# A change to a kernel

A Trainium2 kernel in raw Bass. Each change is traced through the code before it is run; then its result is given, and at the end why.

## The inputs

From the reference program:

~~~python
kernel_name = 'mk_conv_preact_d4_conv_nchw8_r2_9cd7cc'
~~~

The reference program's inputs, by name, type and shape:

~~~text
x: float32 [16, 8, 256, 256]
L1_conv_ln_gamma: float32 [128]
L1_conv_ln_beta: float32 [128]
L1_conv_in_proj_w: float32 [512, 128]
L1_conv_conv_w: float32 [256, 1, 4]
L1_conv_conv_b: float32 [256]
L1_conv_x_proj_w: float32 [72, 256]
L1_conv_dt_proj_w: float32 [256, 8]
L1_conv_dt_proj_b: float32 [256]
L1_conv_A_log: float32 [256, 32]
L1_conv_D: float32 [256]
L1_conv_out_proj_w: float32 [128, 256]
L2_conv_weight: float32 [8, 8, 3, 3]
L2_conv_bias: float32 [8]
L3_conv_weight: float32 [8, 8, 3, 3]
L3_conv_bias: float32 [8]
~~~

## The kernel

This version passes the check below. Parts that the changes do not touch are left out, as marked.

~~~python
from contextlib import ExitStack
import concourse.bass as bass
from concourse import mybir
F32 = mybir.dt.float32
BF16 = mybir.dt.bfloat16
ALU = mybir.AluOpType
ACT = mybir.ActivationFunctionType
P = 128
B, C, H, W = 16, 8, 256, 256
R = 4
TH, TW = H // R, W // R
L = TH * TW
BAND = H // (P // C)
NB = H // BAND
BANDS = BAND // R
T = 512
NC = L // T
TROWS = T // TW
CB = T // W
DI = 256
NH = DI // P
S = 32
DTR = 8
TAPS = 4
PAD = TAPS - 1
XR = 2 * S + DTR
ER = 2 * 3 * C
BORDER = -2.0
EPS = 1e-5
RING = 2
AHEAD = 4
C_GROUP, C_RING = 2, 4
A_RING = 3
LAG = 3
GS = 5
LOG_EXP = "natural_log_exp_and_others"
CENTER, VAR, OUT = 0, 1, 5
X_AT, Z_AT = ((4, 6, 7, 8), (9, 10, 11, 12)), ((13,), (14,))
XPROJ, DT_AT = (17, 18), ((20,), (22,))
SKIP, GATE, STORE_X2 = 2, 3, OUT + 1
SCALE, LAYER_NORM, BASE = VAR - 1, VAR + 2, 8
SILU, SPLIT_REST, SPLIT_MID, SPLIT_LO, STORE_C = 15, 18, 20, 20, 19
SPLUS_IN, SOFTPLUS, SUM_DT, DT_X, NEXT_G1 = (21, 22), 23, (23, 25), (26, 28), 30
PLACES = ((15, 16, 19, 21), (23, 24, 25, 26), (28, 30, S + 2, S + 2))
CONV_AT = {}
# ... lines 46 to 49 left out
MEAN_AT = {"joint": (0, 23), "z1": (3, 29), "x1": (6, 24)}
VAR_AT = {"joint": (0, 26), "z1": (4, 0), "x1": (6, 26)}
DIL_SLOTS = (6, 8, 10, 12, 14, 16, 19)
PADDED_AT = ((0, 29), (4, 4))
LOAD_Z = (0, STORE_X2 + 1)
# ... lines 55 to 57 left out
NORMS = {"raw_first": (RAW, RAW + 1), "x1_first": (X1, X1 + 1), "joint": (RAW, Z0 + 1), "z1": (Z1, Z1 + 1),
         "x1": (X1, X1 + 1), "z0_last": (Z0, Z0 + 1), "z1_last": (Z1, Z1 + 1)}
def tensor_extras(c, s):
    at_state = {("center", c): [CENTER], ("var", c): [VAR], ("out", c): [OUT, OUT], ("xproj", c): XPROJ}
    for half in range(NH):
        at_state["x", c, half] = X_AT[half]
        at_state["z", c, half] = Z_AT[half]
        at_state["dt", c, half] = DT_AT[half]
    work = [(part, use) for use, states in at_state.items() for part, at in enumerate(states) if at == s]
    for (n, k), states in CONV_AT.items():
        work += [(part, ("conv", n, k)) for part, at in enumerate(states) if at == c * S + s]
    for name in MEAN_AT:
        if MEAN_AT[name] == (c, s):
            work.append((0, ("gn_mean", name)))
        if VAR_AT[name] == (c, s):
            work.append((0, ("gn_var", name)))
    return work
def n_parts(use):
    return {"x": TAPS, "conv": 4, "conv_last": 4, "out": NH, "out_last": NH, "xproj": NH}.get(use[0], 1)
def bank_of(use):
    return 0 if use[0] in ("center", "var", "x", "z", "xproj", "dt") else 1
FIRST_USES = [("gn_mean", "raw_first"), ("gn_var", "raw_first"), ("gn_mean", "x1_first"), ("gn_var", "x1_first"),
              ("center", -1), ("var", -1), ("x", -1, 0), ("x", -1, 1), ("z", -1, 0), ("z", -1, 1), ("xproj", -1),
              ("dt", -1, 0), ("dt", -1, 1)]
BODY_USES = [use for c in range(NC) for s in range(S) for part, use in tensor_extras(c, s)
             if part == n_parts(use) - 1]
LAST_USES = ([("out_last", 0), ("gn_mean", "z0_last"), ("gn_var", "z0_last")] + [("conv_last", 0, k) for k in range(NC)]
             + [("gn_mean", "z1_last"), ("gn_var", "z1_last")] + [("conv_last", 1, k) for k in range(NC)])
BY_BANK = [[[use for use in uses if bank_of(use) == bank] for uses in (FIRST_USES, BODY_USES, LAST_USES)]
           for bank in range(2)]
def build(nc, x, scan_w, conv_w, const, out):
    x1_dram = nc.dram_tensor("x1_dram", (C, TH, R, R, TW), F32, kind="Internal").ap()
    x2_dram = nc.dram_tensor("x2_dram", (TH, P, TW), F32, kind="Internal").ap()
    c_dram = nc.dram_tensor("c_dram", (2, S, T), F32, kind="Internal").ap()
    with ExitStack() as ctx:
        def sb(name, shape, dt=F32):
            return ctx.enter_context(nc.sbuf_tensor(name, shape, dt))
        def ps(name, shape):
            return ctx.enter_context(nc.psum_tensor(name, shape, F32))
        def sem(name):
            return ctx.enter_context(nc.semaphore(name))
        center_m = sb("center_m", [P, P])
        mean_m = sb("mean_m", [P, P])
        ident = sb("ident", [P, P])
        group_m = sb("group_m", [P, P])
        group_z = sb("group_z", [P, P])
        halo_keep = sb("halo_keep", [P, 4])
        select = sb("select", [3 * S, S * P], BF16)
        w_x = sb("w_x", [P, TAPS, DI])
        w_z = sb("w_z", [P, DI])
        w_xp = sb("w_xp", [P, NH, XR])
        w_dt = sb("w_dt", [2 * S + DTR, DI])
        w_out = sb("w_out", [P, NH, P])
        conv_bias = sb("conv_bias", [P, NH])
        dt_bias = sb("dt_bias", [P, NH])
        d_skip = sb("d_skip", [P, NH])
        a_neg = sb("a_neg", [P, NH * S])
# ... lines 115 to 122 left out
        x1 = sb("x1", [P, L])
# ... lines 124 to 139 left out
        cen = sb("cen", [P, T])
        sq = sb("sq", [P, T])
        rstd = sb("rstd", [P, T])
        xz = sb("xz", [P, 2, NH, T])
        xc = sb("xc", [P, 2, NH, T])
        zs = sb("zs", [P, 2, NH, T])
        dt = sb("dt", [P, 2, NH, T])
        dtx = sb("dtx", [P, 2, NH, T])
        rest = sq[0:S, :]
        parts = sb("parts", [S, 3, T], BF16)
        c_rows = dt_rows = cen
        b_parts = sb("b_parts", [3 * S, 2, T], BF16)
        u_in = sb("u_in", [P, RING, NH, T])
        h = sb("h", [P, RING, NH, T])
        hc = sb("hc", [P, RING, NH, T])
        c_sb = sb("c_sb", [P, C_RING, C_GROUP, T])
        carry = sb("carry", [P, NH, S])
        proj_ps = ps("proj_ps", [P, T])
        side_ps = ps("side_ps", [P, T])
        b_ps = ps("b_ps", [P, T])
        a_ps = ps("a_ps", [P, A_RING, T])
        y_ps = ps("y_ps", [P, NH, T])
        weights_in = sem("weights_in")
# ... lines 163 to 165 left out
        setup_a = sem("setup_a")
# ... lines 167 to 192 left out
        lo_done = sem("part_lo")
        parts_in = sem("parts_moved")
        exp_done = sem("dt_exp")
        ln_done = sem("dt_ln")
        dt_done = sem("dt_done")
        dtx_done = sem("dtx_done")
        b_cast = sem("b_broadcast")
        c_stored = sem("c_rows_stored")
        c_in = [sem(f"c_group_in{r}") for r in range(C_RING)]
        u_made = sem("state_input")
        a_made = sem("decay")
        h_done = sem("h_done")
        kept = sem("carry_kept")
        hc_done = sem("hc_done")
        summed = sem("y_summed")
        skip_done = sem("y_plus_skip")
        gated = sem("y_gated")
        block = ctx.enter_context(nc.Block())
        def used(b, *use):
            first, body, last = BY_BANK[bank_of(use)]
            if use in first:
                return first.index(use) + 1
            if use in last:
                return len(first) + B * len(body) + last.index(use) + 1
            return b * len(body) + len(first) + body.index(use) + 1
        def read(b, *use):
            return used(b, *use) + 1
        def norm_number(b, name):
            if name in ("raw_first", "x1_first"):
                return ("raw_first", "x1_first").index(name)
            if name in ("z0_last", "z1_last"):
                return 2 + 3 * B + ("z0_last", "z1_last").index(name)
            return b * 3 + 2 + ("joint", "z1", "x1").index(name)
        def chunk(b, c, n=1):
            return (b * NC + (c + 1)) * n
        def state(b, c, s, n=1):
            return (b * (NC * S) + (c * S + s + 1 + AHEAD)) * n
        def start_ahead(engine, *semaphores, n=1):
            for semaphore in semaphores:
                engine.sem_inc(semaphore, AHEAD * n)
        def kept_state(b, c, s):
            return b * ((NC - 1) * S) + (c * S + s + 1)
        def behind(c, s, n):
            at = c * S + s - n
            return at // S, at % S
        def a_slot(s_at, half):
            n = s_at * NH + half
            return n % A_RING if n < UNITS - UNITS % A_RING else n - (UNITS - UNITS % A_RING)
        def a_free(b, c, s, half):
            n = (c * S + s) * NH + half
            slot, at = a_slot(c * S + s, half), n - 1
            while a_slot(at % UNITS // NH, at % NH) != slot:
                at -= 1
            return b * UNITS + at + 1 + AHEAD * NH
        def c_loads(b, c, k):
            return ((b * NC + c) * GROUPS + k) // C_RING * 16 + 16
        N_WEIGHTS = 33
        UNITS, GROUPS = NC * S * NH, S // C_GROUP
        SETUP_V = 4 + TAPS + 2 * (9 + 6)
        SETUP_P = 8
        DIL_AT = [4 + 6 * (k + 1) + 1 + (k == BANDS - 1) for k in range(BANDS)]
        DIL = DIL_AT[-1]
        @block.sync
        def _(sp):
            def load(dst, src):
                sp.dma_start(dst, src).then_inc(weights_in, 16)
# ... lines 259 to 282 left out
            for n in range(2):
# ... lines 284 to 286 left out
                load(w_edge[n][ER:ER + 1, :], conv_w[f"bias{n}"])
            sp.dma_start(x1[0:3 * S, :], const["select"]).then_inc(select_in, 16)
            def load_raw(image):
                img = x[bass.ds(image, 1)].rearrange("o c (g r) w -> (o c g) (r w)", r=BAND)
                sp.dma_start(raw[:, 1:BAND + 1, :], img).then_inc(raw_in, 16)
                sp.dma_start(raw[1:P, 0:1, :], img[0:P - 1, (BAND - 1) * W:]).then_inc(raw_in, 16)
                sp.dma_start(raw[0:P - 1, BAND + 1:, :], img[1:P, 0:W]).then_inc(raw_in, 16)
            def store_x1_rows(number, k):
                sp.wait_ge(dil, number * DIL + DIL_AT[k])
                sp.dma_start(x1_dram.rearrange("c (g l) r q w -> l (c g) r (q w)", l=BANDS)[k],
                             vmax[:, :, 0:W]).then_inc(x1_rows_out, 16)
            def load_x1(number):
                sp.wait_ge(x1_rows_out, number * (BANDS * 16) + BANDS * 16)
                for ch in range(C):
                    sp.dma_start(x1[ch * R * R:(ch + 1) * R * R, :].rearrange("p (t w) -> p t w", w=TW),
                                 x1_dram[ch].rearrange("t r q w -> (r q) t w")).then_inc(x1_in, 16)
            def move_parts(b, c):
                sp.wait_ge(lo_done, chunk(b, c + 1))
                for k in range(3):
                    if k == 2:
                        sp.wait_ge(c_stored, chunk(b, c + 1, 16))
                    sp.dma_start(b_parts[k * S:(k + 1) * S, (c + 1) % 2, :], parts[:, k, :]).then_inc(parts_in, 16)
            def store_c(b, c):
                sp.wait_ge(hi_done, chunk(b, c + 1))
                sp.dma_start(c_dram[(c + 1) % 2], c_rows[S:2 * S, :]).then_inc(c_stored, 16)
            def load_c(b, c, k):
                if k >= C_RING:
                    sp.wait_ge(hc_done, state(b, c, (k - C_RING) * C_GROUP + C_GROUP - 1))
                rows = c_dram[(c + k // GROUPS) % 2, k % GROUPS * C_GROUP:(k % GROUPS + 1) * C_GROUP, :]
                sp.dma_start(c_sb[:, k % C_RING], rows.partition_broadcast(P)).then_inc(c_in[k % C_RING], 16)
            def store_x2(b, use):
                c = use[1]
                sp.wait_ge(side_emptied, read(b, *use))
                if c == 1:
                    sp.wait_ge(z_in, b * (BANDS * 16) + BANDS * 16)
                at = (c - 1) % NC
                sp.dma_start(x2_dram[at * TROWS:(at + 1) * TROWS].rearrange("t p w -> p t w"),
                             x2[:, (c + 1) % 2].rearrange("p (t w) -> p t w", w=TW)).then_inc(x2_out, 16)
            def load_z(b):
                sp.wait_ge(x2_out, chunk(b, 0, 16) + 16)
                for k in range(BANDS):
                    sp.dma_start(z[k * C * R:(k + 1) * C * R, :].rearrange("p (g w) -> p g w", g=NB),
                                 z_source(k)).then_inc(z_in, 16)
            def z_source(k):
                return x2_dram.rearrange("t p w -> t (p w)").rearrange("(g l) (m v) -> l m g v", l=BANDS, v=W)[k]
            def load_edge(b, n, k, conv="conv"):
                if k < 2:
                    sp.wait_ge(padded_done, b * 2 + n + 1)
                else:
                    sp.wait_ge(side_filled, used(b, conv, n, k - 2))
                for dw in range(3):
                    sp.dma_start(edge[dw * C:(dw + 1) * C, k % 2, :].rearrange("p (g w) -> p g w", w=W),
                                 padded[P - C * R + R - 1:P:R, CB * k:CB * (k + 1), dw:dw + W]).then_inc(edge_in[k % 2], 16)
                    sp.dma_start(edge[(3 + dw) * C:(4 + dw) * C, k % 2, :].rearrange("p (g w) -> p g w", w=W),
                                 padded[0:C * R:R, CB * k + 2:CB * (k + 1) + 2, dw:dw + W]).then_inc(edge_in[k % 2], 16)
            def store_output(b, image, conv="conv"):
                sp.wait_ge(side_emptied, read(b, conv, 1, NC - 1))
                for k in range(BANDS):
                    for r in range(R):
                        rows = raw[k * C * R + r:(k + 1) * C * R:R, 1:BAND + 1, :]
                        sp.dma_start(out_rows(image, k * R + r), rows).then_inc(stored, 16)
            def out_rows(image, r):
                return out[bass.ds(image, 1)].rearrange("o c (g r) w -> r (o c) g w", r=BAND)[r]
# ... lines 350 to 353 left out
            load_raw(0)
            for k in range(BANDS):
                store_x1_rows(0, k)
            sp.wait_ge(setup_a, 2)
            load_x1(0)
            store_c(0, -1)
            move_parts(0, -1)
            for k in range(C_RING):
                load_c(0, 0, k)
            sp.sem_inc(stored, BAND * 16)
            with sp.Fori(0, B) as b:
                image_ahead, image_behind = sp.snap((b + 1) % B), sp.snap((b + (B - 1)) % B)
                for c in range(NC):
                    for s in range(S):
                        if (c, s) == (0, 0):
                            sp.wait_ge(stored, b * (BAND * 16) + BAND * 16)
                            load_raw(image_ahead)
                        if s == STORE_X2:
                            store_x2(b, ("out", c))
                        if (c, s) == LOAD_Z:
                            load_z(b)
                        if s == STORE_C:
                            store_c(b, c)
                        if s == SPLIT_LO:
                            move_parts(b, c)
                        if s % C_GROUP == C_GROUP - 1:
                            load_c(b, c, s // C_GROUP + C_RING)
                        if s == DIL_SLOTS[-1] and 1 <= c <= BANDS:
                            store_x1_rows(b + 1, c - 1)
                        if (c, s) == X1_LOAD:
                            sp.wait_ge(base_done, chunk(b, NC - 1))
                            load_x1(b + 1)
                        for n in range(2):
                            if (c, s) == PADDED_AT[n]:
                                load_edge(b, n, 0)
                                load_edge(b, n, 1)
                            for k in range(2, NC):
# ... lines 391 to 395 left out
            store_x2(B, ("out_last", 0))
            load_z(B)
            for n in range(2):
                for k in range(NC):
                    load_edge(B, n, k, "conv_last")
            store_output(B, B - 1, "conv_last")
            sp.wait_ge(stored, (B + 2) * BAND * 16)
            for r in range(C_RING):
                sp.wait_ge(c_in[r], c_loads(B, 0, r))
        @block.gpsimd
        def _(pool):
            pool.memset(w_edge[0][:, :], 0.0).then_inc(edge_zero, 1)
            pool.memset(w_edge[1][:, :], 0.0).then_inc(edge_zero, 1)
            pool.memset(raw[:, :, :], 0.0).then_inc(setup_p, 1)
            pool.memset(padded[:, :, :], 0.0).then_inc(setup_p, 1)
            pool.memset(edge[:, :, :], 1.0).then_inc(setup_p, 1)
            pool.memset(z[:, :], 0.0).then_inc(setup_p, 1)
            for nothing in (xc[:, 1], zs[:, 1], x2[:, 1, :], hc[:, :, :, :]):
                pool.memset(nothing, 0.0).then_inc(setup_p, 1)
            def scale_tokens(b, c):
                pool.wait_ge(rstd_done, chunk(b, c + 1))
                pool.tensor_tensor(cen[:, :], cen[:, :], rstd[:, :], ALU.mult).then_inc(scaled, 1)
            def make_base(b, c):
                pool.wait_ge(g1_done, chunk(b, c + 1))
                pool.wait_ge(x2_out, chunk(b, c, 16) + 16)
                at = (c + 1) % NC
                pool.tensor_tensor(x2[:, at % 2], x1[:, at * T:(at + 1) * T], g1[:, :], ALU.add).then_inc(base_done, 1)
            def softplus_sum(b, c, half):
                pool.wait_ge(ln_done, chunk(b, c + 1))
                pool.tensor_tensor(dt[:, (c + 1) % 2, half], xz[:, 0, half], xz[:, 1, half],
                                   ALU.add).then_inc(dt_done, 1)
            def dt_times_x(b, c, half):
                pool.wait_ge(dt_done, chunk(b, c + 1, NH) - (NH - 1 - half))
                pool.wait_ge(silu_done, chunk(b, c + 1))
                at = (c + 1) % 2
                pool.tensor_tensor(dtx[:, at, half], dt[:, at, half], xc[:, at, half], ALU.mult).then_inc(dtx_done, 1)
            pool.wait_ge(g1_done, 1)
            pool.tensor_tensor(x2[:, 0], x1[:, 0:T], g1[:, :], ALU.add).then_inc(base_done, 1)
            scale_tokens(0, -1)
            for half in range(NH):
                softplus_sum(0, -1, half)
            for half in range(NH):
                dt_times_x(0, -1, half)
            start_ahead(pool, hc_done)
            with pool.Fori(0, B) as b:
                for c in range(NC):
                    for s in range(S):
                        if s % C_GROUP == 0:
                            k = s // C_GROUP
                            pool.wait_ge(c_in[k % C_RING], c_loads(b, c, k))
                        pool.wait_ge(h_done, state(b, c, s, NH))
                        pool.wait_ge(summed, state(b, *behind(c, s, RING)))
                        pool.tensor_tensor(hc[:, s % RING], h[:, s % RING],
                                           c_sb[:, s // C_GROUP % C_RING, s % C_GROUP:s % C_GROUP + 1, :].broadcast_to([P, NH, T]),
                                           ALU.mult).then_inc(hc_done, 1)
                        if s == SCALE:
                            scale_tokens(b, c)
                        if s == BASE:
                            make_base(b, c)
                        for half in range(NH):
                            if s == SUM_DT[half]:
                                softplus_sum(b, c, half)
                            if s == DT_X[half]:
                                dt_times_x(b, c, half)
        @block.scalar
        def _(act):
            act.preload_act_table_set(LOG_EXP)
            act.wait_ge(weights_in, N_WEIGHTS * 16)
            act.activation(a_neg[:, :], a_neg[:, :], ACT.Exp).then_inc(setup_a, 1)
            act.wait_ge(select_in, 16)
            act.activation(select[:, :], x1[0:3 * S, :], ACT.Copy).then_inc(setup_a, 1)
            act.wait_ge(setup_v, 1)
            def group_rstd(b, name):
                lo, hi = NORMS[name]
                act.wait_ge(side_filled, used(b, "gn_var", name))
                act.activation(g_log[:, lo:hi], side_ps[:, 0:hi - lo], ACT.Ln, bias=eps_col[:, :]).then_inc(side_emptied, 1)
                act.wait_ge(side_emptied, read(b, "gn_var", name))
                act.activation(g_rstd[:, lo:hi], g_log[:, lo:hi], ACT.Exp, scale=-0.5).then_inc(ga, 1)
            def centered(b, c):
                act.wait_ge(proj_filled, used(b, "center", c))
                act.wait_ge(c_stored, chunk(b, c, 16))
                act.activation(cen[:, :], proj_ps[:, :], ACT.Copy)
                act.activation(sq[:, :], proj_ps[:, :], ACT.Square).then_inc(proj_emptied, 1)
            def token_rstd(b, c):
                act.wait_ge(proj_filled, used(b, "var", c))
                act.activation(rstd[:, :], proj_ps[:, :], ACT.Ln, bias=eps_col[:, :]).then_inc(proj_emptied, 1)
                act.wait_ge(proj_emptied, read(b, "var", c))
                act.activation(rstd[:, :], rstd[:, :], ACT.Exp, scale=-0.5).then_inc(rstd_done, 1)
            def layer_norm(b, c):
                if (c + 1) % NC:
                    act.activation(u_ln[:, 0:PAD], u_ln[:, T:T + PAD], ACT.Copy).then_inc(carry_u, 1)
                else:
                    act.memzero(u_ln[:, 0:PAD]).then_inc(carry_u, 1)
                act.wait_ge(carry_u, chunk(b, c + 1))
                act.wait_ge(scaled, chunk(b, c + 1))
                act.activation(u_ln[:, PAD:], cen[:, :], ACT.Identity, bias=beta[:, :],
                               scale=gamma[:, :]).then_inc(u_done, 1)
            def copy_x(b, c, half):
                act.wait_ge(proj_filled, used(b, "x", c, half))
                act.activation(xz[:, 0, half], proj_ps[:, :], ACT.Identity,
                               bias=conv_bias[:, half:half + 1]).then_inc(proj_emptied, 1)
            def copy_z(b, c, half):
                act.wait_ge(proj_filled, used(b, "z", c, half))
                act.activation(xz[:, 1, half], proj_ps[:, :], ACT.Copy).then_inc(proj_emptied, 1)
            def silus(b, c):
                act.wait_ge(proj_emptied, read(b, "z", c, NH - 1))
                act.activation(xc[:, (c + 1) % 2], xz[:, 0], ACT.Silu)
                act.activation(zs[:, (c + 1) % 2], xz[:, 1], ACT.Silu).then_inc(silu_done, 1)
                act.preload_act_table_set(LOG_EXP)
            def split_hi(b, c):
                act.wait_ge(proj_filled, used(b, "xproj", c))
                act.activation(dt_rows[2 * S:XR, :], proj_ps[2 * S:XR, :], ACT.Copy)
                act.activation(c_rows[S:2 * S, :], proj_ps[S:2 * S, :], ACT.Copy)
                act.activation(parts[:, 0, :], proj_ps[0:S, :], ACT.Copy).then_inc(hi_done, 1)
            def split_mid(b, c):
                act.wait_ge(proj_emptied, read(b, "xproj", c))
                act.activation(parts[:, 1, :], rest[:, :], ACT.Copy).then_inc(mid_done, 1)
            def softplus_in(b, c, half):
                act.wait_ge(proj_filled, used(b, "dt", c, half))
                act.activation(xz[:, 0, half], proj_ps[:, :], ACT.Abs, bias=dt_bias[:, half:half + 1])
                act.activation(xz[:, 1, half], proj_ps[:, :], ACT.Relu,
                               bias=dt_bias[:, half:half + 1]).then_inc(proj_emptied, 1)
            def softplus_log(b, c):
                act.wait_ge(proj_emptied, read(b, "dt", c, NH - 1))
                act.activation(xz[:, 0], xz[:, 0], ACT.Exp, scale=-1.0).then_inc(exp_done, 1)
                act.wait_ge(exp_done, chunk(b, c + 1))
                act.activation(xz[:, 0], xz[:, 0], ACT.Ln, bias=1.0).then_inc(ln_done, 1)
            def make_decay(b, c, s):
                if s == 0:
                    act.wait_ge(dt_done, chunk(b, c, NH))
                for half in range(NH):
                    act.wait_ge(h_done, a_free(b, c, s, half))
                    at = half * S + s
                    act.activation(a_ps[:, a_slot(c * S + s, half)], dt[:, c % 2, half], ACT.Exp,
                                   scale=a_neg[:, at:at + 1]).then_inc(a_made, 1)
            def keep(b, c, s):
                act.wait_ge(h_done, state(b, c, s, NH))
                act.activation(carry[:, :, s:s + 1], h[:, s % RING, :, T - 1:T], ACT.Copy).then_inc(kept, 1)
            group_rstd(0, "raw_first")
            group_rstd(0, "x1_first")
# ... lines 536 to 584 left out
        def _(pe):
            pe.wait_ge(weights_in, N_WEIGHTS * 16)
            pe.wait_ge(setup_v, SETUP_V)
            pe.wait_ge(setup_a, 2)
            pe.wait_ge(setup_p, SETUP_P)
            def take_scratch(b, *use):
                pe.wait_ge(proj_emptied if bank_of(use) == 0 else side_emptied, used(b, *use))
            def group_product(b, name, rhs):
                lo, hi = NORMS[name]
                for n in range(lo, hi):
                    mm = pe.matmul(side_ps[:, n - lo:n - lo + 1], (group_z if n in (Z0, Z1) else group_m)[:, :],
                                   rhs(n), start=True, stop=True, skip_group_check=True)
                mm.then_inc(side_filled, 1)
            def group_mean(b, name):
                pe.wait_ge(gs, norm_number(b, name) * GS + 1)
                take_scratch(b, "gn_mean", name)
                group_product(b, name, lambda n: mv[:, n, 0:1])
            def group_var(b, name):
                pe.wait_ge(gs, norm_number(b, name) * GS + 4)
                take_scratch(b, "gn_var", name)
                group_product(b, name, lambda n: g_var[:, n:n + 1])
            def center(b, c):
                pe.wait_ge(g1_done, chunk(b, c + 1))
                take_scratch(b, "center", c)
                pe.matmul(proj_ps[:, :], center_m[:, :], g1[:, :], start=True, stop=True).then_inc(proj_filled, 1)
            def variance(b, c):
                take_scratch(b, "var", c)
                pe.matmul(proj_ps[:, :], mean_m[:, :], sq[:, :], start=True, stop=True).then_inc(proj_filled, 1)
            def project_x(b, c, half, tap):
                if tap == 0:
                    pe.wait_ge(u_done, chunk(b, c + 1))
                    take_scratch(b, "x", c, half)
                mm = pe.matmul(proj_ps[:, :], w_x[:, tap, half * P:(half + 1) * P], u_ln[:, tap:tap + T],
                               start=(tap == 0), stop=(tap == TAPS - 1), skip_group_check=True)
                if tap == TAPS - 1:
                    mm.then_inc(proj_filled, 1)
            def project_z(b, c, half):
                take_scratch(b, "z", c, half)
                pe.matmul(proj_ps[:, :], w_z[:, half * P:(half + 1) * P], u_ln[:, PAD:],
                          start=True, stop=True).then_inc(proj_filled, 1)
            def x_proj(b, c, half):
                if half == 0:
                    pe.wait_ge(silu_done, chunk(b, c + 1))
                    take_scratch(b, "xproj", c)
                mm = pe.matmul(proj_ps[0:XR, :], w_xp[:, half, :], xc[:, (c + 1) % 2, half],
                               start=(half == 0), stop=(half == NH - 1), skip_group_check=True)
                if half == NH - 1:
                    mm.then_inc(proj_filled, 1)
            def dt_proj(b, c, half):
                pe.wait_ge(hi_done, chunk(b, c + 1))
                take_scratch(b, "dt", c, half)
                pe.matmul(proj_ps[:, :], w_dt[2 * S:XR, half * P:(half + 1) * P], dt_rows[2 * S:XR, :],
                          start=True, stop=True).then_inc(proj_filled, 1)
            def out_proj(b, use, half):
                c = use[1]
                if half == 0:
                    pe.wait_ge(gated, chunk(b, c))
                    take_scratch(b, *use)
                mm = pe.matmul(side_ps[:, :], w_out[:, half, :], xc[:, (c + 1) % 2, half],
                               start=(half == 0), stop=(half == NH - 1), skip_group_check=True)
                if half == NH - 1:
                    mm.then_inc(side_filled, 1)
            def sum_states(b, c, s):
                pe.wait_ge(hc_done, state(b, c, s))
                for half in range(NH):
                    if s == 0:
                        pe.wait_ge(skip_done, chunk(b, c, NH) - (NH - 1 - half))
                    mm = pe.matmul(y_ps[:, half], ident[:, :], hc[:, s % RING, half],
                                   start=(s == 0), stop=(s == S - 1), skip_group_check=True)
                mm.then_inc(summed, 1)
            def convolve(b, use, part):
# ... lines 656 to 663 left out
                else:
                    pe.wait_ge(edge_in[k % 2], b * (NC * 6 * 16) + ((n * NC + k) // 2 + 1) * (6 * 16))
                    pe.matmul(side_ps[:, :], w_edge[n][:, :], edge[0:ER + 1, k % 2, :],
                              start=False, stop=True, skip_group_check=True).then_inc(side_filled, 1)
            def extra(b, part, use):
                name, *at = use
                if name in ("conv", "conv_last"):
                    convolve(b, use, part)
                elif name in ("out", "out_last"):
                    out_proj(b, use, part)
                elif name == "x":
                    project_x(b, *at, part)
                elif name == "xproj":
                    x_proj(b, *at, part)
                else:
                    {"center": center, "var": variance, "z": project_z, "dt": dt_proj,
                     "gn_mean": group_mean, "gn_var": group_var}[name](b, *at)
# ... lines 681 to 683 left out
            for use in FIRST_USES:
                for part in range(n_parts(use)):
                    extra(0, part, use)
            start_ahead(pe, b_cast)
            pe.sem_inc(summed, AHEAD - LAG)
            with pe.Fori(0, B) as b:
                for c in range(NC):
                    pe.wait_ge(parts_in, chunk(b, c, 3 * 16))
                    for s in range(S):
                        sel = select[:, s * P:(s + 1) * P]
                        pe.wait_ge(u_made, state(b, *behind(c, s, 1)))
                        pe.matmul(b_ps[:, :], sel, b_parts[:, c % 2, :], start=True, stop=True).then_inc(b_cast, 1)
                        sum_states(b, *behind(c, s, LAG))
                        for part, use in tensor_extras(c, s):
                            extra(b, part, use)
            for s in range(LAG):
                sum_states(B, *behind(0, s, LAG))
            for use in LAST_USES:
                for part in range(n_parts(use)):
                    extra(B, part, use)
        @block.vector
        def _(dve):
            steps = 0
            def own(ins):
                nonlocal steps
                steps += 1
                ins.then_inc(setup_v, 1)
                dve.wait_ge(setup_v, steps)
            own(dve.memset(eps_col[:, :], EPS))
            dve.wait_ge(weights_in, N_WEIGHTS * 16)
            dve.wait_ge(setup_a, 1)
            own(dve.tensor_scalar(a_neg[:, :], a_neg[:, :], -1.0, None, ALU.mult))
            for k in reversed(range(TAPS)):
# ... lines 717 to 719 left out
            for n in range(2):
                for dw in range(3):
                    for kh in range(3):
# ... lines 723 to 729 left out
                        if kh:
                            own(dve.tensor_tensor(w_main[n][:, dw, :], w_main[n][:, dw, :], cen[:, 0:P], ALU.add))
            def partition_stats(kind, k, src):
                return dve.bn_stats(stats[:, kind, k, :], src)
            def raw_stats(k):
                return partition_stats(RAW, k, raw[:, 1 + 2 * k:3 + 2 * k, :].rearrange("p a w -> p (a w)"))
            def z_stats(kind, k):
                return partition_stats(kind, k, z[:, k * T:(k + 1) * T])
            def x1_stats(k):
                return partition_stats(X1, k, x1[:, k * T:(k + 1) * T])
            def group_local(b, name):
                lo, hi = NORMS[name]
                dve.wait_ge(st, norm_number(b, name) + 1)
                dve.memset(spare[:, :], 0.0)
                for n in range(lo, hi):
                    last = dve.bn_aggr(mv[:, n, :], stats[:, n, :, :])
                last.then_inc(gs, 1)
            def group_deviation(b, name):
                lo, hi = NORMS[name]
                at = norm_number(b, name) * GS
                dve.wait_ge(side_filled, used(b, "gn_mean", name))
                dve.tensor_copy(g_mean[:, lo:hi], side_ps[:, 0:hi - lo]).then_inc(side_emptied, 1)
                dve.wait_ge(side_emptied, read(b, "gn_mean", name))
                dve.tensor_tensor(g_dev[:, lo:hi], mv[:, lo:hi, 0], g_mean[:, lo:hi], ALU.subtract).then_inc(gs, 1)
                dve.wait_ge(gs, at + 2)
                dve.tensor_tensor(g_dev[:, lo:hi], g_dev[:, lo:hi], g_dev[:, lo:hi], ALU.mult).then_inc(gs, 1)
                dve.wait_ge(gs, at + 3)
                dve.tensor_tensor(g_var[:, lo:hi], g_dev[:, lo:hi], mv[:, lo:hi, 1], ALU.add).then_inc(gs, 1)
            def group_shift(b, name):
                lo, hi = NORMS[name]
                dve.wait_ge(ga, norm_number(b, name) + 1)
                dve.scalar_tensor_tensor(out=g_shift[:, lo:hi], in0=g_mean[:, lo:hi], scalar=-1.0,
                                         in1=g_rstd[:, lo:hi], op0=ALU.mult, op1=ALU.mult).then_inc(gs, 1)
                dve.wait_ge(gs, norm_number(b, name) * GS + 5)
            def normed(kind, dst, src):
                return dve.tensor_scalar(dst, src, g_rstd[:, kind:kind + 1], g_shift[:, kind:kind + 1],
                                         ALU.mult, ALU.add)
            def scale_step(number, at, ins):
                ins.then_inc(dil, 1)
                dve.wait_ge(dil, number * DIL + at)
            def halo_scales(number):
                for side in range(2):
                    keep, fill = halo_keep[:, 2 * side:2 * side + 1], halo_keep[:, 2 * side + 1:2 * side + 2]
                    scale_step(number, 1 + 2 * side,
                               dve.tensor_scalar(halo[:, 2 * side:2 * side + 1], keep, g_rstd[:, RAW:RAW + 1], None,
                                                    ALU.mult))
                    scale_step(number, 2 + 2 * side,
                               dve.scalar_tensor_tensor(out=halo[:, 2 * side + 1:2 * side + 2], in0=keep,
                                                           scalar=g_shift[:, RAW:RAW + 1], in1=fill,
                                                           op0=ALU.mult, op1=ALU.add))
# ... lines 780 to 812 left out
            def make_g1(b, c):
                at = (c + 2) % NC
                dve.wait_ge(proj_filled, used(b, "center", c))
                dve.wait_ge(base_done, chunk(b, c + 1))
                normed(X1, g1[:, :], x1[:, at * T:(at + 1) * T]).then_inc(g1_done, 1)
            def pad(b, n):
                normed(Z0 + n, padded[:, 1:NB + 1, 1:W + 1].rearrange("p g (w q) -> p g q w", q=R),
                       z[:, :].rearrange("p (g q w) -> p g q w", g=NB, q=R)).then_inc(padded_done, 1)
            def add_conv(b, use):
                _, n, k = use
                dve.wait_ge(side_filled, used(b, *use))
                block_z = z[:, k * T:(k + 1) * T].rearrange("p (g q w) -> p g q w", g=CB, q=R)
                block_o = raw[:, 1 + CB * k:1 + CB * (k + 1), :].rearrange("p g (w q) -> p g q w", q=R)
                dve.tensor_tensor(block_o if n else block_z, side_ps[:, :].rearrange("p (g w q) -> p g q w", g=CB, q=R),
                                  block_z, ALU.add).then_inc(side_emptied, 1)
            def conv_stats(b, use):
                k = use[2]
                dve.wait_ge(side_emptied, read(b, *use))
                last = z_stats(Z1, k)
                if k == NC - 1:
                    last.then_inc(st, 1)
            def make_u(b, c, s):
                if s == 0:
                    dve.wait_ge(dtx_done, chunk(b, c, NH))
                dve.wait_ge(b_cast, state(b, c, s))
                dve.wait_ge(h_done, state(b, *behind(c, s, RING), NH))
                dve.tensor_tensor(u_in[:, s % RING], dtx[:, c % 2],
                                  b_ps[:, :].unsqueeze(1).broadcast_to([P, NH, T]), ALU.mult).then_inc(u_made, 1)
            def scan(b, c, s, half):
                r = s % RING
                if half == 0:
                    dve.wait_ge(hc_done, state(b, *behind(c, s, RING)))
                    if (c or s >= RING) and (c < NC - 1 or s < RING):
                        dve.wait_ge(kept, kept_state(b, *behind(c, s, RING)))
                    dve.wait_ge(u_made, state(b, c, s))
                dve.wait_ge(a_made, state(b, c, s, NH) - (NH - 1 - half))
                start = carry[:, half, s:s + 1] if c else 0.0
                dve.tensor_tensor_scan(h[:, r, half], a_ps[:, a_slot(c * S + s, half)], u_in[:, r, half], start,
                                       ALU.mult, ALU.add).then_inc(h_done, 1)
            def split_rest(b, c):
                dve.wait_ge(hi_done, chunk(b, c + 1))
                dve.tensor_tensor(rest[:, :], proj_ps[0:S, :], parts[:, 0, :], ALU.subtract).then_inc(proj_emptied, 1)
            def split_lo(b, c):
                dve.wait_ge(mid_done, chunk(b, c + 1))
                dve.tensor_tensor(parts[:, 2, :], rest[:, :], parts[:, 1, :], ALU.subtract).then_inc(lo_done, 1)
            def add_skip(b, c):
                for half in range(NH):
                    dve.wait_ge(summed, state(b, *behind(c, 0, 1)))
                    dve.scalar_tensor_tensor(out=xc[:, (c + 1) % 2, half], in0=xc[:, (c + 1) % 2, half],
                                             scalar=d_skip[:, half:half + 1], in1=y_ps[:, half],
                                             op0=ALU.mult, op1=ALU.add).then_inc(skip_done, 1)
            def gate(b, c):
                dve.wait_ge(skip_done, chunk(b, c, NH))
                dve.tensor_tensor(xc[:, (c + 1) % 2], xc[:, (c + 1) % 2], zs[:, (c + 1) % 2],
                                  ALU.mult).then_inc(gated, 1)
            def residual(b, use):
                c = use[1]
                dve.wait_ge(side_filled, used(b, *use))
                dve.tensor_tensor(x2[:, (c + 1) % 2], x2[:, (c + 1) % 2], side_ps[:, :],
                                  ALU.add).then_inc(side_emptied, 1)
# ... lines 873 to 890 left out
            group_deviation(0, "x1_first")
            group_shift(0, "x1_first")
            normed(X1, g1[:, :], x1[:, 0:T]).then_inc(g1_done, 1)
            make_g1(0, -1)
            split_rest(0, -1)
            split_lo(0, -1)
            start_ahead(dve, u_made)
            start_ahead(dve, h_done, n=NH)
            with dve.Fori(0, B) as b:
                make_u(b, 0, 0)
                for c in range(NC):
                    for s in range(S):
                        scan(b, c, s, 0)
                        if s == SKIP:
                            add_skip(b, c)
                        if s + 1 < S or c + 1 < NC:
                            make_u(b, *behind(c, s, -1))
                        scan(b, c, s, 1)
                        if s == GATE:
                            gate(b, c)
                        if s == OUT:
                            residual(b, ("out", c))
                        if s == SPLIT_REST:
                            split_rest(b, c)
                        if s == SPLIT_LO:
# ... lines 916 to 971 left out
def tables():
# ... lines 973 to 976 left out
    select = np.tile(np.kron(np.eye(S), np.ones((1, P))), (3, 1))
# ... lines 978 to 980 left out
    row = np.arange(P) // (C * R) * R + np.arange(P) % R
# ... lines 982 to 987 left out
def kernel(x, L1_conv_ln_gamma, L1_conv_ln_beta, L1_conv_in_proj_w, L1_conv_conv_w, L1_conv_conv_b,
# ... lines 989 to 993 left out
    def column(a):
        return np.asarray(a).reshape(-1, 1)
# ... lines 996 to 1005 left out
    for n, (w, bias) in enumerate(((L2_conv_weight, L2_conv_bias), (L3_conv_weight, L3_conv_bias))):
        w = np.asarray(w)
        by_tap = w.transpose(1, 2, 3, 0).reshape(C, 9 * C)
        convs[f"main{n}"] = np.tile(np.repeat(by_tap, R, axis=0), (BANDS, 1))
        convs[f"above{n}"] = w[:, :, 0, :].transpose(2, 1, 0).reshape(3 * C, C)
        convs[f"below{n}"] = w[:, :, 2, :].transpose(2, 1, 0).reshape(3 * C, C)
        convs[f"bias{n}"] = np.tile(np.repeat(np.asarray(bias), R), BANDS).reshape(1, P)
    nc = bacc.Bacc("TRN2", target_bir_lowering=False, num_devices=1)
    arrays = {}
    def give(name, a):
        a = np.ascontiguousarray(a)
        arrays[name] = a
        return nc.dram_tensor(name, a.shape, mybir.dt.from_np(a.dtype), kind="ExternalInput").ap()
# ... lines 1019 to 1022 left out
    out = nc.dram_tensor("out", (B, C, H, W), F32, kind="ExternalOutput").ap()
# ... lines 1024 to 1026 left out
~~~

## The check

Each version is built for the chip and then run in the instruction-level simulator with its race detector on. The run must end, and the outputs must be finite and agree with the reference within bounds. A version can fail by a data race, a semaphore race, a deadlock, NaN or inf, wrong values, a read of memory that it has not written, or a refusal by the build. The simulator fills memory that was never written with NaN and refuses most reads of bytes that still belong to an earlier tile.

## Change 1, to the kernel above

~~~diff
--- before.py
+++ after.py
@@ -29,8 +29,13 @@
 EPS = 1e-5
 RING = 2
 AHEAD = 4
-C_GROUP, C_RING = 2, 4
+C_GROUP, C_RING = 1, 4
 A_RING = 3
+U_RING = 4
+B_RING = 2
+POOL_U = [s for s in range(S) if (13 * s + 20) % S < 12]
+DVE_U = [s for s in range(S) if s not in POOL_U]
+ND, NP = len(DVE_U), len(POOL_U)
 LAG = 3
 GS = 5
 LOG_EXP = "natural_log_exp_and_others"
@@ -88,7 +93,7 @@
 def build(nc, x, scan_w, conv_w, const, out):
     x1_dram = nc.dram_tensor("x1_dram", (C, TH, R, R, TW), F32, kind="Internal").ap()
     x2_dram = nc.dram_tensor("x2_dram", (TH, P, TW), F32, kind="Internal").ap()
-    c_dram = nc.dram_tensor("c_dram", (2, S, T), F32, kind="Internal").ap()
+    bc_dram = nc.dram_tensor("bc_dram", (2, 2 * S, T), F32, kind="Internal").ap()
     with ExitStack() as ctx:
         def sb(name, shape, dt=F32):
             return ctx.enter_context(nc.sbuf_tensor(name, shape, dt))
@@ -102,7 +107,7 @@
         group_m = sb("group_m", [P, P])
         group_z = sb("group_z", [P, P])
         halo_keep = sb("halo_keep", [P, 4])
-        select = sb("select", [3 * S, S * P], BF16)
+        select = sb("select", [3 * S, ND * P], BF16)
         w_x = sb("w_x", [P, TAPS, DI])
         w_z = sb("w_z", [P, DI])
         w_xp = sb("w_xp", [P, NH, XR])
@@ -147,9 +152,10 @@
         dtx = sb("dtx", [P, 2, NH, T])
         rest = sq[0:S, :]
         parts = sb("parts", [S, 3, T], BF16)
-        c_rows = dt_rows = cen
+        bc_rows = dt_rows = cen
         b_parts = sb("b_parts", [3 * S, 2, T], BF16)
-        u_in = sb("u_in", [P, RING, NH, T])
+        u_in = sb("u_in", [P, U_RING, NH, T])
+        b_sb = sb("b_sb", [P, B_RING, T])
         h = sb("h", [P, RING, NH, T])
         hc = sb("hc", [P, RING, NH, T])
         c_sb = sb("c_sb", [P, C_RING, C_GROUP, T])
@@ -199,7 +205,9 @@
         b_cast = sem("b_broadcast")
         c_stored = sem("c_rows_stored")
         c_in = [sem(f"c_group_in{r}") for r in range(C_RING)]
-        u_made = sem("state_input")
+        u_made = sem("state_input_by_vector")
+        pu_made = sem("state_input_by_pool")
+        b_in = [sem(f"b_row_in{r}") for r in range(B_RING)]
         a_made = sem("decay")
         h_done = sem("h_done")
         kept = sem("carry_kept")
@@ -230,6 +238,14 @@
         def start_ahead(engine, *semaphores, n=1):
             for semaphore in semaphores:
                 engine.sem_inc(semaphore, AHEAD * n)
+        def made_by_vector(b, c, s):
+            return (b * NC + c) * ND + DVE_U.index(s) + 1 + AHEAD
+        def made_by_pool(b, j):
+            return b * (NC * NP) + j + 1 + AHEAD
+        def pool_index(c, s):
+            return c * NP + POOL_U.index(s)
+        def b_loads(b, j):
+            return (b * (NC * NP) + j) // B_RING * 16 + 16
         def kept_state(b, c, s):
             return b * ((NC - 1) * S) + (c * S + s + 1)
         def behind(c, s, n):
@@ -308,12 +324,19 @@
                     sp.dma_start(b_parts[k * S:(k + 1) * S, (c + 1) % 2, :], parts[:, k, :]).then_inc(parts_in, 16)
             def store_c(b, c):
                 sp.wait_ge(hi_done, chunk(b, c + 1))
-                sp.dma_start(c_dram[(c + 1) % 2], c_rows[S:2 * S, :]).then_inc(c_stored, 16)
+                sp.dma_start(bc_dram[(c + 1) % 2], bc_rows[0:2 * S, :]).then_inc(c_stored, 16)
             def load_c(b, c, k):
                 if k >= C_RING:
                     sp.wait_ge(hc_done, state(b, c, (k - C_RING) * C_GROUP + C_GROUP - 1))
-                rows = c_dram[(c + k // GROUPS) % 2, k % GROUPS * C_GROUP:(k % GROUPS + 1) * C_GROUP, :]
+                first = S + k % GROUPS * C_GROUP
+                rows = bc_dram[(c + k // GROUPS) % 2, first:first + C_GROUP, :]
                 sp.dma_start(c_sb[:, k % C_RING], rows.partition_broadcast(P)).then_inc(c_in[k % C_RING], 16)
+            def load_b(b, j):
+                if j >= B_RING:
+                    sp.wait_ge(pu_made, made_by_pool(b, j - B_RING))
+                row = POOL_U[j % NP]
+                sp.dma_start(b_sb[:, j % B_RING, :],
+                             bc_dram[j // NP % 2, row:row + 1, :].partition_broadcast(P)).then_inc(b_in[j % B_RING], 16)
             def store_x2(b, use):
                 c = use[1]
                 sp.wait_ge(side_emptied, read(b, *use))
@@ -360,6 +383,8 @@
             move_parts(0, -1)
             for k in range(C_RING):
                 load_c(0, 0, k)
+            for j in range(B_RING):
+                load_b(0, j)
             sp.sem_inc(stored, BAND * 16)
             with sp.Fori(0, B) as b:
                 image_ahead, image_behind = sp.snap((b + 1) % B), sp.snap((b + (B - 1)) % B)
@@ -378,6 +403,8 @@
                             move_parts(b, c)
                         if s % C_GROUP == C_GROUP - 1:
                             load_c(b, c, s // C_GROUP + C_RING)
+                        if (s + U_RING) % S in POOL_U:
+                            load_b(b, pool_index(*behind(c, s, -U_RING)) + B_RING)
                         if s == DIL_SLOTS[-1] and 1 <= c <= BANDS:
                             store_x1_rows(b + 1, c - 1)
                         if (c, s) == X1_LOAD:
@@ -402,6 +429,9 @@
             sp.wait_ge(stored, (B + 2) * BAND * 16)
             for r in range(C_RING):
                 sp.wait_ge(c_in[r], c_loads(B, 0, r))
+            ahead = sum(s < U_RING for s in POOL_U)
+            for j in range(ahead, ahead + B_RING):
+                sp.wait_ge(b_in[j % B_RING], b_loads(B, j))
         @block.gpsimd
         def _(pool):
             pool.memset(w_edge[0][:, :], 0.0).then_inc(edge_zero, 1)
@@ -429,6 +459,16 @@
                 pool.wait_ge(silu_done, chunk(b, c + 1))
                 at = (c + 1) % 2
                 pool.tensor_tensor(dtx[:, at, half], dt[:, at, half], xc[:, at, half], ALU.mult).then_inc(dtx_done, 1)
+            def make_u(b, c, s):
+                j = pool_index(c, s)
+                if s == POOL_U[0]:
+                    pool.wait_ge(dtx_done, chunk(b, c, NH))
+                pool.wait_ge(b_in[j % B_RING], b_loads(b, j))
+                if c or s >= U_RING:
+                    pool.wait_ge(h_done, state(b, *behind(c, s, U_RING), NH))
+                pool.tensor_tensor(u_in[:, s % U_RING], dtx[:, c % 2],
+                                   b_sb[:, j % B_RING:j % B_RING + 1, :].broadcast_to([P, NH, T]),
+                                   ALU.mult).then_inc(pu_made, 1)
             pool.wait_ge(g1_done, 1)
             pool.tensor_tensor(x2[:, 0], x1[:, 0:T], g1[:, :], ALU.add).then_inc(base_done, 1)
             scale_tokens(0, -1)
@@ -436,7 +476,10 @@
                 softplus_sum(0, -1, half)
             for half in range(NH):
                 dt_times_x(0, -1, half)
-            start_ahead(pool, hc_done)
+            start_ahead(pool, hc_done, pu_made)
+            for s in range(U_RING):
+                if s in POOL_U:
+                    make_u(0, 0, s)
             with pool.Fori(0, B) as b:
                 for c in range(NC):
                     for s in range(S):
@@ -457,13 +500,17 @@
                                 softplus_sum(b, c, half)
                             if s == DT_X[half]:
                                 dt_times_x(b, c, half)
+                        if (s + U_RING) % S in POOL_U:
+                            make_u(b, *behind(c, s, -U_RING))
         @block.scalar
         def _(act):
             act.preload_act_table_set(LOG_EXP)
             act.wait_ge(weights_in, N_WEIGHTS * 16)
             act.activation(a_neg[:, :], a_neg[:, :], ACT.Exp).then_inc(setup_a, 1)
             act.wait_ge(select_in, 16)
-            act.activation(select[:, :], x1[0:3 * S, :], ACT.Copy).then_inc(setup_a, 1)
+            for k, s in enumerate(DVE_U):
+                made = act.activation(select[:, k * P:(k + 1) * P], x1[0:3 * S, s * P:(s + 1) * P], ACT.Copy)
+            made.then_inc(setup_a, 1)
             act.wait_ge(setup_v, 1)
             def group_rstd(b, name):
                 lo, hi = NORMS[name]
@@ -505,7 +552,7 @@
             def split_hi(b, c):
                 act.wait_ge(proj_filled, used(b, "xproj", c))
                 act.activation(dt_rows[2 * S:XR, :], proj_ps[2 * S:XR, :], ACT.Copy)
-                act.activation(c_rows[S:2 * S, :], proj_ps[S:2 * S, :], ACT.Copy)
+                act.activation(bc_rows[0:2 * S, :], proj_ps[0:2 * S, :], ACT.Copy)
                 act.activation(parts[:, 0, :], proj_ps[0:S, :], ACT.Copy).then_inc(hi_done, 1)
             def split_mid(b, c):
                 act.wait_ge(proj_emptied, read(b, "xproj", c))
@@ -690,9 +737,11 @@
                 for c in range(NC):
                     pe.wait_ge(parts_in, chunk(b, c, 3 * 16))
                     for s in range(S):
-                        sel = select[:, s * P:(s + 1) * P]
-                        pe.wait_ge(u_made, state(b, *behind(c, s, 1)))
-                        pe.matmul(b_ps[:, :], sel, b_parts[:, c % 2, :], start=True, stop=True).then_inc(b_cast, 1)
+                        if s in DVE_U:
+                            k = DVE_U.index(s)
+                            pe.wait_ge(u_made, made_by_vector(b, c, s) - 1)
+                            pe.matmul(b_ps[:, :], select[:, k * P:(k + 1) * P], b_parts[:, c % 2, :],
+                                      start=True, stop=True).then_inc(b_cast, 1)
                         sum_states(b, *behind(c, s, LAG))
                         for part, use in tensor_extras(c, s):
                             extra(b, part, use)
@@ -832,11 +881,12 @@
                 if k == NC - 1:
                     last.then_inc(st, 1)
             def make_u(b, c, s):
-                if s == 0:
+                if s == DVE_U[0]:
                     dve.wait_ge(dtx_done, chunk(b, c, NH))
-                dve.wait_ge(b_cast, state(b, c, s))
-                dve.wait_ge(h_done, state(b, *behind(c, s, RING), NH))
-                dve.tensor_tensor(u_in[:, s % RING], dtx[:, c % 2],
+                dve.wait_ge(b_cast, made_by_vector(b, c, s))
+                if c or s >= U_RING:
+                    dve.wait_ge(h_done, state(b, *behind(c, s, U_RING), NH))
+                dve.tensor_tensor(u_in[:, s % U_RING], dtx[:, c % 2],
                                   b_ps[:, :].unsqueeze(1).broadcast_to([P, NH, T]), ALU.mult).then_inc(u_made, 1)
             def scan(b, c, s, half):
                 r = s % RING
@@ -844,10 +894,13 @@
                     dve.wait_ge(hc_done, state(b, *behind(c, s, RING)))
                     if (c or s >= RING) and (c < NC - 1 or s < RING):
                         dve.wait_ge(kept, kept_state(b, *behind(c, s, RING)))
-                    dve.wait_ge(u_made, state(b, c, s))
+                    if s in DVE_U:
+                        dve.wait_ge(u_made, made_by_vector(b, c, s))
+                    else:
+                        dve.wait_ge(pu_made, made_by_pool(b, pool_index(c, s)))
                 dve.wait_ge(a_made, state(b, c, s, NH) - (NH - 1 - half))
                 start = carry[:, half, s:s + 1] if c else 0.0
-                dve.tensor_tensor_scan(h[:, r, half], a_ps[:, a_slot(c * S + s, half)], u_in[:, r, half], start,
+                dve.tensor_tensor_scan(h[:, r, half], a_ps[:, a_slot(c * S + s, half)], u_in[:, s % U_RING, half], start,
                                        ALU.mult, ALU.add).then_inc(h_done, 1)
             def split_rest(b, c):
                 dve.wait_ge(hi_done, chunk(b, c + 1))
@@ -897,13 +950,14 @@
             start_ahead(dve, u_made)
             start_ahead(dve, h_done, n=NH)
             with dve.Fori(0, B) as b:
-                make_u(b, 0, 0)
+                if 0 in DVE_U:
+                    make_u(b, 0, 0)
                 for c in range(NC):
                     for s in range(S):
                         scan(b, c, s, 0)
                         if s == SKIP:
                             add_skip(b, c)
-                        if s + 1 < S or c + 1 < NC:
+                        if (s + 1 < S or c + 1 < NC) and (s + 1) % S in DVE_U:
                             make_u(b, *behind(c, s, -1))
                         scan(b, c, s, 1)
                         if s == GATE:
~~~

### Trace

1. Hunks in order.
- Constants: C_GROUP 2 to 1; new U_RING=4, B_RING=2, POOL_U, DVE_U, ND, NP.
- c_dram becomes bc_dram with 2*S rows; `select` shrinks to ND*P columns.
- c_rows becomes bc_rows (alias of `cen`); `u_in` gets 4 slots; `b_sb` is new.
- New semaphores pu_made and b_in[0..1]; new helpers made_by_vector, made_by_pool, pool_index, b_loads.
- SP: store_c stores 64 rows, load_c indexes from row S, new load_b, a prologue of load_b, a loop call, final waits.
- Pool: make_u, its prologue and loop calls, start_ahead of pu_made.
- Activation: `select` copied per DVE_U state; split_hi copies 64 rows.
- PE: the B broadcast only for DVE_U states.
- DVE: make_u and scan waits, u_in slot s % U_RING, make_u only for DVE_U.

2. Sets. L=4096, NC=8, S=32. (13s+20)%32 < 12 holds for s = 1, 4, 6, 9, 11, 14, 16, 19, 21, 26, 28, 31. So NP=12, ND=20, DVE_U[0]=0, POOL_U[0]=1, and NC*NP=96, which is even, so j % 2 agrees across images.

3. Space per partition. u_in adds 2*2*512*4 = 8192 bytes and b_sb adds 2*2048 = 4096. c_sb loses 4*2048 = 8192 and select loses 12*128*2 = 3072. The net is +1024 bytes. Some allocations are left out, so the total cannot be formed; growth is small.

4. Operands. Pool's new make_u reads dtx and b_sb and writes u_in, all SBUF; it touches no PSUM, which the Trainium skill's PSUM page forbids to GpSimd. split_hi reads partitions 0..63 of proj_ps and writes the same partitions of cen. Both are legal.

5. Are bc_rows 0..31 free when overwritten? Activation wrote cen with 32..71 at the same point before, and the earlier readers, scale_tokens and layer_norm, precede it through `scaled`, `u_done` and the x, silu and xproj chain. The next `centered` waits `c_stored`, which now covers all 64 rows. The rows are held until the store has landed.

6. Select. PE uses `select[:, k * P:(k + 1) * P]` with k = DVE_U.index(s), and Activation fills block k from x1 block s. The last of the 20 copies carries the increment to setup_a; load_x1 waits setup_a 2 before overwriting x1. The in-order Activation engine completes the earlier copies before it, so both readers are covered.

7. PE and DVE counts. For s=0: PE waits u_made >= made_by_vector-1 = 4, met by start_ahead. b_cast goes to 5 and DVE waits 5. For s=2 (index 1): PE waits 5, DVE waits b_cast 6. Chunk 1, s=0: 20+1+4 = 25, PE waits 24, equal to 4+20. These match.

8. C ring. GROUPS=32; the prologue loads k=0..3, and SP at state s loads k=s+4 after hc_done of state s, which is the last reader of that slot. At s=28, k=32 takes the next chunk's row; SP has passed store_c (s=19) and the c_stored wait in move_parts (s=20). Pool waits c_loads(0,0,4)=32 on c_in[0], which that load supplies. Every k is loaded once.

9. u_in reuse. A writer of (c,s) waits h_done for (c,s-4). The wait is skipped for c=0, s<4. At image 1, slot 0 was last read by scan (7,28); scan (7,30) waited hc_done of (7,28), and Pool had waited h_done for it, so DVE has that order. Pool's (b,8,1) has c=8 and does wait.

10. B ring: is every row index j loaded once and in order? Prologue on SP: `for j in range(B_RING): load_b(0, j)` loads j=0 and j=1. In the loop: `if (s + U_RING) % S in POOL_U: load_b(b, pool_index(*behind(c, s, -U_RING)) + B_RING)`. At (0,0), behind gives (0,4), pool_index is 1, so j=3. At (0,2): (0,6), index 2, j=4. At (0,5): (0,9), j=5. No call gives j=2 in the first image. At (7,29) the call is pool_index(8,1)+2 = 98, which is j=2 of the next image, so only the first image lacks it.

11. Does the Pool side also start late enough to balance? Its prologue runs make_u for s in 0..3 that lie in POOL_U: s=1, j=0. The loop begins with s=4, j=1. Each loop load is two ahead of the make beside it, so the prologue would have to cover j=0, 1 and 2. The final SP waits use ahead=1 and j=1, 2 at b=B, which count j=2 as already loaded: b_loads(16,2) = 770*16 on b_in[0]. Issued loads on slot 0 number 1+48*16 = 769. The accounting disagrees by exactly one load.

12. Semaphore values at the first trip. pu_made starts at 4. Pool makes j=0 after b_in[0] >= 16: pu_made=5. At Pool (0,0) j=1 waits b_in[1] >= 16: met, pu_made=6. At Pool (0,2), j=2 waits b_in[0] >= b_loads(0,2) = 2//2*16+16 = 32. b_in[0] holds 16.

13. Which instruction can raise b_in[0]? The next slot-0 load is load_b(0,4) at SP (0,2). First load_b(0,3) waits made_by_pool(0,1)=6, met. Then load_b(0,4) waits pu_made >= made_by_pool(0,2) = 2+1+4 = 7. pu_made is 6, and only Pool's j=2 raises it to 7. Pool waits for SP, and SP waits for Pool. DVE then stops at scan (0,6), which waits pu_made >= 7, and the other engines stop behind it.

14. Could left-out lines supply the load? load_b is a name this change adds, and the diff shows every added line; lines 350 to 353 and 391 to 395 are unchanged. None can call it.

15. Anything met earlier? load_b(0,0) and load_b(0,1) follow move_parts, which waited c_stored, so bc_dram is written. Pool's first make_u waits dtx_done=2 and b_in[0]=16. load_b(0,3) overwrites slot 1 only after j=1 was made. No unordered access is seen before state 6.

16. The cycle in step 13 is fixed by counts alone and met on every schedule in the first chunk. The forecast is a hang: Pool waits for b_in[0]=32 and SP waits for pu_made=7.

Verdict before the run: it deadlocks (chance of passing: 2 in 100).

### Result

The version deadlocked.

~~~text
DeadlockException: Deadlock detected!
simulate(): machine quiescent with 18 timeline(s) still parked — deadlock:
  Core 0: PL waits for SP, SP waits for PL.
  The program has branches, so an instruction said to be still to come may never run.
  Core 0: PL is stuck at I-2219 (EventSemaphore, just before kernel.py:469): b_row_in0 (Sem146) is 16 and must be >= 32. SP I-175 (DMACopy, kernel.py:338) would add 16, but SP is stuck at it; 47 more instructions would add to it.
  Core 0: SP is stuck at I-175 (DMACopy, kernel.py:338): state_input_by_pool (Sem145) is 6 and must be >= 7. PL I-2175 (TensorTensor, kernel.py:469) adds 1 on each pass of its loop, and PL is stuck in that loop at I-2219; 95 more instructions would add to it.
  Core 0: ACT is stuck at I-7706 (Activation, kernel.py:576): h_done (Sem149) is 18 and must be >= 19. DVE I-14681 (TensorScalarPtr, kernel.py:903) adds 1 on each pass of its loop, and DVE is stuck in that loop at I-14772; 511 more instructions would add to it.
  Core 0: PE is stuck at I-11702 (Matmult, kernel.py:699): hc_done (Sem151) is 7 and must be >= 8. PL I-2158 (TensorTensor, kerne
~~~

## Trying a fix

Steps 10 to 13 found it: b_row_in0 stays 16 below Pool's 32, while SP's next load waits for state_input_by_pool 7 against 6. `for j in range(B_RING)` omits j=2. The prologue must load B_RING rows beyond the one that Pool's prologue consumes, matching the final waits.

~~~diff
--- before.py
+++ after.py
@@ -384,5 +384,5 @@
             for k in range(C_RING):
                 load_c(0, 0, k)
-            for j in range(B_RING):
+            for j in range(B_RING + sum(s < U_RING for s in POOL_U)):
                 load_b(0, j)
             sp.sem_inc(stored, BAND * 16)
~~~

The prologue now loads j=0, 1 and 2. The third waits for pu_made 5, which Pool's prologue supplies without needing SP's loop. Slot 0 then receives 770 loads and slot 1 receives 769, as the final waits require. Space is unchanged. SP now also waits for hc_done at even states, so a left-out load_edge place could expose a later cycle or race, but the printed chains look ordered. Chance of passing: 85 in 100.

The patched version passed the check.

The run confirms that the patch cures the fault: the loads of B rows run on without a gap and the ring counts reach the final waits. It adds one SP wait before the loop, for Pool's first make, and takes back no part of the change. The forecast's doubt about a left-out `load_edge` place did not come true in the simulator; the patched version was not run on a chip.

## Why change 1 failed

The rule comes from the code's own counts: each wait needs an increment that does not lie behind it. For a ring whose loads are counted in this way, the loader's loop has to go on at the index after the last one that its prologue loads. The ring of C kept this before the change: its prologue loads k = 0 to 3, and its first loop call loads k = 4, because Pool reads C only inside its loop and has no head start. A chip running the failing program would hang as well, since no engine could supply either increment.

The trace in hindsight. The cause was reached. Steps 10 to 13 decided it.

Step 13 is false in "DVE then stops at scan (0,6)". Scan (0,5) stops first: it waits hc_done >= 3 + 1 + 4 = 8, while Pool made hc only for states 0 to 2, so hc_done is 7. The message agrees: h_done 18 is 8 + 2*5, so states 0 to 4 are done, and PE also lacks hc_done 8.

Step 11's recount holds. Step 3 formed no space total because allocations are left out; the run shows that the build took the kernel. The trace named no second fault, and the patched version's pass agrees with its closings on `select`, `bc_rows` and `u_in`.

To carry over. When a consumer is given a prologue that runs ahead of its loop, list the indices that the loader's prologue and first loop trips issue, and check that they run on with no gap; here the loader's prologue needed the ring depth plus the consumer's head start.
